# A change to a kernel

A Trainium2 kernel in raw Bass. Each change is traced through the code before it is run; then its result is given, and at the end why.

## The inputs

The reference program's inputs, by name, type and shape:

~~~text
L0_attn_x: float32 [4, 1024, 128]
L0_attn_log_A_diag: float32 [128, 16]
L0_attn_B_w: float32 [16, 128]
L0_attn_C_w: float32 [128, 16]
L0_attn_D_vec: float32 [128]
L0_ffn_ln1_w: float32 [128]
L0_ffn_ln1_b: float32 [128]
L0_ffn_ln2_w: float32 [128]
L0_ffn_ln2_b: float32 [128]
L0_ffn_conv_w: float32 [128, 1, 3]
L0_ffn_attn_w: float32 [128, 384]
L0_ffn_proj_w: float32 [128, 128]
L0_ffn_router_w: float32 [128, 4]
L0_ffn_expert_wv: float32 [4, 128, 1024]
L0_ffn_expert_proj: float32 [4, 512, 128]
~~~

## The kernel

This version passes the check below. Parts that the changes do not touch are left out, as marked.

~~~python
from contextlib import ExitStack
import numpy as np
import concourse.bass as bass
from concourse import mybir
F32 = mybir.dt.float32
BF16 = mybir.dt.bfloat16
U32 = mybir.dt.uint32
ALU = mybir.AluOpType
ACT = mybir.ActivationFunctionType
AX_X = mybir.AxisListType.X
P = 128
NB = 4
T = 1024
D = 128
S = 16
CH = 8
# ... lines 17 to 19 left out
HG = 4
KT = T // P
NE = 4
# ... lines 23 to 32 stand in the diff
HIGH = 0xFFFFF000
RATE_MAX = 1e4
SCALE = float(1.0 / np.sqrt(np.float32(HD)))
# ... lines 36 to 39 left out
C_SIN = C_COS + T
C_DS = C_SIN + T
# ... lines 42 to 45 left out
C_ONE = C_CM + CH
C_LOW = C_ONE + P
C_K = C_LOW + P
C_TI = C_K + NB * KT
C_ER = C_TI + TILES
C_P = C_ER + NE
C_ID = C_P + 1
C_IDZ = C_ID + NB * CH
C_ALL = C_IDZ + 2 * NE
def constants():
# ... lines 56 to 58 left out
    for a in range(2):
        row = 64 * a + n % 64
# ... lines 61 to 85 left out
class Chain:
    def __init__(self, eng, sem):
        self.eng, self.sem, self.base, self.n = eng, sem, 0, 0
    def done(self, ins):
        ins.then_inc(self.sem, 1)
        self.n += 1
    def sync(self):
        self.eng.wait_ge(self.sem, self.base + self.n)
    def link(self, ins):
        self.done(ins)
        self.sync()
# ... lines 97 to 106 left out
    for half in range(2):
# ... lines 108 to 114 left out
EXPU = exp_units()
def place(n, heads, h):
    return h % 2, (h - heads[0]) // 2 * n
def rows(h, k):
# ... lines 119 to 122 left out
def layer_kernel(nc, const, x, log_a, b_w, c_w, d_vec, ln1_w, ln1_b, ln2_w, ln2_b, conv_w,
                 attn_w, proj_w, router_w, expert_wv, expert_proj, out):
    ctx = ExitStack()
    with ctx:
        def sb(name, shape, dt=F32):
            return ctx.enter_context(nc.sbuf_tensor(name, shape, dt))
        def sem(name):
            return ctx.enter_context(nc.semaphore(name))
        cst = sb("cst", [P, C_COS])
        small = sb("small", [P, C_ALL - C_DS])
        def con(at, n):
            return small[:, at - C_DS:at - C_DS + n]
# ... lines 135 to 143 left out
        vecs = sb("vecs", [P, 8])
        x1 = sb("x1", [P, NB, CH, D])
        v_all = sb("v_all", [P, NB, KT, NH, VC])
        o_all = sb("o_all", [P, NB, KT, D])
        eps_t = sb("eps_t", [P, 1])
# ... lines 149 to 170 left out
        ra.at = max(ra.at, region + 8 * 4 * T * 2)
# ... lines 172 to 198 left out
        rb = Region()
        qs, ks = [], []
        for g in range(HG):
            qs.append(rb(f"qs{g}", [P, 2, T], F32R))
            ks.append(rb(f"ks{g}", [P, 2, T], F32R))
        vs = [rb(f"vs{g}", [P, KT, 4, VW]) for g in range(2)]
        pT = [rb(f"pT{n}", [P, T]) for n in range(4)]
        oT = [rb(f"oT{n}", [P, 512]) for n in range(2)]
        mx = [rb(f"mx{n}", [P, 2, 2, KT]) for n in range(2)]
        mxb = [rb(f"mxb{n}", [P, 2, 2, 4]) for n in range(2)]
# ... lines 209 to 220 stand in the diff
        scc = [rc(f"scc{u}", [P, 2, CH]) for u in range(2)]
        lmax = rc("lmax", [P, CH])
        pick = rc("pick", [P, CH, NE])
# ... lines 224 to 228 left out
        rank = rc("rank", [P, CH])
        count = rc("count", [P, NE])
        zero8 = rc("zero8", [P, CH])
# ... lines 232 to 238 stand in the diff
        jump_e = rc("jump_e", [P, NE])
        past = rc("past", [P, TILES, NE])
        past_j = rc("past_j", [P, TILES, NE])
# ... lines 242 to 265 stand in the diff
        s_set_act = sem("setup_act")
        s_set_dve = sem("setup_dve")
        s_set_pool = sem("setup_pool")
# ... lines 269 to 313 left out
        s_otr = sem("o_transposed")
        s_oca = sem("o_turned")
# ... lines 316 to 323 stand in the diff
        s_lg = sem("logits_ready")
# ... lines 325 to 361 stand in the diff
        MROW = 16 * 2
        HALF0 = sum(1 for e in EXPU if e[0] == 0)
# ... lines 364 to 379 left out
        PLACE = {p: i for i, p in enumerate(PLACES)}
# ... lines 381 to 384 left out
        AT_P = (2, 12, 23, 33)
        AT_Z = (7, 18, 29, 38)
        AT_L = (9, 20, 31, 39)
# ... lines 388 to 397 stand in the diff
            for r in range(2):
                for c in range(2):
# ... lines 400 to 405 left out
                if not first:
                    eng.dma_start(qs[g][64 * r + KR:64 * r + KM, :, :].bitcast(F32),
                                  zero2[:, :].unsqueeze(1).broadcast_to([2, 2, T])).then_inc(s_stage[g], 16)
        @block.sync
        def _(sp):
# ... lines 411 to 456 left out
            def load_experts(two):
                for e in two:
                    sp.dma_start(w_exp[:, e, 0:2 * DFF], expert_wv[e]).then_inc(s_experts, 16)
                    sp.dma_start(w_exp[:, e, 2 * DFF:WE].rearrange("p (f d) -> p f d", d=D),
# ... lines 461 to 479 left out
            sp.dma_start(h_sorted[NE * REGION:ROWS, :].rearrange("(e p) d -> p e d", p=P),
                         zrow[:, NE:2 * NE, :]).then_inc(s_zero, 16)
            sp.wait_ge(s_plan, 1)
# ... lines 483 to 519 stand in the diff
            def tp(out_, in_, k=P):
                return nc.tensor.transpose(out_, in_, ident[0:k, 0:k])
            pe.sem_inc(s_mr, MR_CREDIT)
            pe.sem_inc(s_ex, EX_CREDIT)
            for u in range(2):
                pe.sem_inc(s_vc[u], VC_CREDIT)
                pe.sem_inc(s_rope[u], ROPE_CREDIT)
            pe.sem_inc(s_oc, OC_CREDIT)
            pe.wait_ge(s_params, 16 * 8)
            tp(ps[:, 0, 0:S], bw_s[:, :], S).then_inc(s_set_pe, 1)
            pe.wait_ge(s_set_dve, 1)
            tp(ps[:, 1, 0:P], a_rep[:, :, :].rearrange("d j s -> d (j s)"))
            tp(ps[:, 1, P:2 * P], c_rep[:, :, :].rearrange("d j s -> d (j s)"))
            tp(ps[:, 2, 0:G], lg_g[:, :], G)
            tp(ps[:, 2, G:2 * G], cw_g[:, :], G).then_inc(s_set_pe, 1)
            pe.wait_ge(s_set_dve, 2)
            with pe.Fori(0, 2) as i:
                for u in range(2):
                    pe.wait_ge(s_x[u], 16 * i + 16)
                    pe.wait_ge(s_vc[u], i + VC_CREDIT)
                    for r in range(CH):
                        last = tp(ps[:, 4 * u + r // 4, (r % 4) * P:(r % 4 + 1) * P], xt[u][:, r, :])
# ... lines 542 to 645 left out
            def exp_unit(n, g, idx):
                half, j, q0, nq, heads = EXPU[idx]
# ... lines 648 to 665 left out
            def weigh(n, par, idx):
                half, j, q0, nq, heads = EXPU[idx]
# ... lines 668 to 672 left out
                if j == 0:
                    pe.wait_ge(s_oc, 2 * n + half + OC_CREDIT)
# ... lines 675 to 683 left out
            def turn_max(n, par, bank):
                pe.wait_ge(s_mg, n + 1)
                pe.sem_inc(s_mgr, 1)
                tp(ps[0:64, bank, 0:P], mxs[par][:, :, :, :, :].rearrange("p r j s t -> p (r j s t)")).then_inc(s_mt, 1)
            def turn_out(n, half, bank=5):
                pe.wait_ge(s_oc, 2 * n + half + 1 + OC_CREDIT)
# ... lines 690 to 704 left out
            def turn_o(b):
# ... lines 706 to 710 left out
                elif b < NB - 1:
                    pe.wait_ge(s_x2, b)
# ... lines 713 to 796 left out
            pe.wait_ge(s_experts, 16 * 2 * NE)
            pe.wait_ge(s_on, 2 * 4 * NB)
# ... lines 799 to 856 stand in the diff
            for u in range(2):
                act.sem_inc(s_stored[u], STORED_CREDIT)
            act.sem_inc(s_pv, PV_CREDIT)
            for g in range(HG):
                act.sem_inc(s_stage[g], STAGE_CREDIT)
            act.sem_inc(s_ot, OT_CREDIT)
            act.wait_ge(s_params, 16 * 8)
            A(lg_d[:, :], lg_d[:, :], ACT.Exp)
            A(lg_g[:, :], lg_g[:, :], ACT.Exp).then_inc(s_set_act, 1)
            act.wait_ge(s_set_dve, 2)
            A(pu[:, :], aT[:, :], ACT.Exp, scale=small[:, C_PU - C_DS:C_PU - C_DS + 1])
            for r in range(CH):
                at = C_PI - C_DS + r
                A(pi[:, r, :], aT[:, :], ACT.Exp, scale=small[:, at:at + 1])
                last = A(ph[:, r, :], aG[:, :], ACT.Exp, scale=-float(r + 1))
# ... lines 872 to 874 left out
            for i in range(2):
                for u in range(2):
                    act.wait_ge(s_xtr[u], i + 1)
                    A(xT[u][:, 0:4, :], ps[:, 4 * u, :].rearrange("p (r c) -> p r c", c=P),
                      ACT.Copy).then_inc(s_xTa[u], 1)
                for u in range(2):
                    for m in range(2):
                        act.wait_ge(s_var[u], 2 * i + m + 1)
                        src = mv[u][:, :, 1] if m == 0 else sc[u][:, 3, :]
                        A(sc[u][:, 4 * m, :], src, ACT.Sqrt, bias=eps_t[:, 0:1]).then_inc(s_sd[u], 1)
                    act.wait_ge(s_hzt[u], i + 1)
                    slots = hT[u][:, 2:T + 2].rearrange("c (p r) -> c r p", r=CH)
# ... lines 887 to 891 left out
                if i == 1:
                    for g in range(HG):
                        A(qs[g][:, :, :], cos[:, :].unsqueeze(1).broadcast_to([P, 2, T]), ACT.Identity, scale=0.0)
                        A(ks[g][:, :, :], cos[:, :].unsqueeze(1).broadcast_to([P, 2, T]), ACT.Identity, scale=0.0,
                          bias=con(C_ONE, 1)).then_inc(s_clear, 1)
                        if g == 0:
# ... lines 898 to 900 left out
                            stage(act, 0, 0, first=True)
                for u in range(2):
                    act.wait_ge(s_v[u], i + 1)
                    for h in range(2):
                        last = A(v_all[:, 2 * i + u, 4 * h:4 * h + 4, :, 0:HD],
                                 ps[:, 4 * u + h, :].rearrange("p (t h d) -> p t h d", t=4, d=HD), ACT.Copy)
                    last.then_inc(s_vc[u], 1)
            def negate_max(n, bank, first=False):
                act.wait_ge(s_mt, n + 1)
                if not first:
                    act.wait_ge(s_mrow, MROW * n)
                A(m_neg[:, :], ps[0:64, bank, 0:P], ACT.Copy, scale=-1.0).then_inc(s_mn, 1)
            def copy_out(n, half):
                units = HALF0 if half == 0 else NEU
                act.wait_ge(s_pv, NEU * n + units + PV_CREDIT)
                act.wait_ge(s_ot, 2 * n + half - 1 + OT_CREDIT)
                A(oT[half][:, :], ps[:, 4, :], ACT.Copy).then_inc(s_oc, 1)
            def beside(at):
                for b in range(NB):
                    if at == AT_O[b] + 1:
                        if b == 0:
                            act.wait_ge(s_es, NEU * (4 * NB - 2))
                        act.wait_ge(s_otr, b + 1)
# ... lines 924 to 932 stand in the diff
                          bias=vecs[:, 3:4]).then_inc(s_h2, 1)
            def exp_unit(n, k):
                half, j, q0, nq, heads = EXPU[k]
# ... lines 936 to 939 left out
                A(pT[k % 4][:, 0:w].rearrange("p (r q) -> p r q", r=2), ps[:, pair:pair + 2, 0:w // 2],
                  ACT.Exp, scale=SCALE).then_inc(s_ex, 1)
# ... lines 942 to 957 left out
            step(4 * NB, at=0)
            step(4 * NB + 1, head=False, at=NEU)
# ... lines 960 to 1010 stand in the diff
            chain = Chain(dve, s_dve)
            for u in range(2):
                dve.sem_inc(s_low[u], LOW_CREDIT)
            def merge_halves(to, stats, tmp):
                m0, m1, v0, v1 = (stats[:, :, c] for c in (1, 4, 2, 5))
                V.tensor_tensor(tmp[:, 0, :], m0, m1, ALU.add)
                V.tensor_tensor(tmp[:, 1, :], m0, m1, ALU.subtract)
                chain.link(V.tensor_tensor(tmp[:, 2, :], v0, v1, ALU.add))
                V.tensor_scalar(to[:, :, 0], tmp[:, 0, :], 0.5, None, ALU.mult)
                chain.link(V.scalar_tensor_tensor(out=tmp[:, 3, :], in0=tmp[:, 1, :], scalar=0.25,
                                                  in1=tmp[:, 1, :], op0=ALU.mult, op1=ALU.mult))
                return V.scalar_tensor_tensor(out=to[:, :, 1], in0=tmp[:, 2, :], scalar=1.0 / D,
                                              in1=tmp[:, 3, :], op0=ALU.mult, op1=ALU.add)
            V.memset(eps_t[:, :], EPS)
# ... lines 1025 to 1031 left out
            V.tensor_scalar(d_one[:, :], d_one[:, :], 1.0, None, ALU.add)
            V.tensor_copy(c_rep[:, :, :], cw_d[:, :].unsqueeze(1).broadcast_to([P, CH, S]))
# ... lines 1034 to 1062 left out
            base = chain.n
            with dve.Fori(0, 2) as i:
# ... lines 1065 to 1081 left out
                def first_moments(u):
# ... lines 1083 to 1086 left out
                    merge_halves(mv[u], st[u], hv[u]).then_inc(s_var[u], 1)
                def normalise_mixed(u):
# ... lines 1089 to 1099 left out
                    V.reciprocal(sc[u][:, 5, :], sc[u][:, 4, :]).then_inc(s_x1[u], 1)
                def convolve(u):
                    dve.wait_ge(s_hT[u], i + 1)
                    for k in range(3):
                        if k == 0:
                            ins = V.tensor_scalar(hc[u][:, :], hT[u][:, 0:T], vecs[:, 4:5], None, ALU.mult)
                        else:
                            ins = V.scalar_tensor_tensor(out=hc[u][:, :], in0=hT[u][:, k:T + k],
# ... lines 1108 to 1111 left out
                        else:
                            ins.then_inc(s_hc[u], 1)
                def turn(u, k):
# ... lines 1115 to 1120 left out
                    V.tensor_tensor(tq[k][:, :], tq[k][:, :], tr[k][:, :], ALU.add).then_inc(s_sum[k], 1)
# ... lines 1122 to 1144 left out
            def combine(n, par):
                dve.wait_ge(s_mr, NMU * (n + 1) + MR_CREDIT)
                chain.link(V.tensor_tensor(mx[par][:, :, :, 4:8], mx[par][:, :, :, 4:8], mxb[par][:, :, :, :], ALU.max))
                high, low = mxs[par][:, :, 0, :, :], mxs[par][:, :, 1, :, :]
                chain.link(V.tensor_scalar(high.bitcast(U32), mx[par][:, :, :, :].bitcast(U32), HIGH, None,
                                           ALU.bitwise_and))
                V.tensor_tensor(low, mx[par][:, :, :, :], high, ALU.subtract).then_inc(s_mg, 1)
            def normalise(n, b, eg, half, bank=5):
                dve.wait_ge(s_ot, 2 * n + half + 1 + OT_CREDIT)
                o = ps[:, bank, :].rearrange("p (t h d) -> p t h d", t=4, h=4)
                chain.link(V.reciprocal(rden[half][:, :, :], o[:, :, :, HD]))
                dst = o_all[:, b, 4 * half:4 * half + 4, 32 * eg:32 * eg + 32].rearrange(
                    "p t (h d) -> p t h d", d=HD)
                V.tensor_tensor(dst, o[:, :, :, 0:HD], rden[half][:, :, :].unsqueeze(3).broadcast_to([P, 4, 4, HD]),
                                ALU.mult).then_inc(s_on, 1)
            def step(n, g, b, tail=True):
# ... lines 1161 to 1165 left out
                        normalise(n - 2, b, (g + 2) % 4, 0, ring_bank(n, OUT_0))
                    if idx == AFTER_1 and tail:
                        normalise(n - 2, b, (g + 2) % 4, 1, ring_bank(n, OUT_1))
# ... lines 1169 to 1185 stand in the diff
            def add_and_normalise(b):
                u = b % 2
                dve.wait_ge(s_pj, b + 1)
                if b == 0:
                    V.memset(zero8[:, :], 0.0)
                    V.memset(count[:, :], 0.0)
                if b > 1:
                    dve.wait_ge(s_acc, b - 1)
# ... lines 1194 to 1206 stand in the diff
                lg = ps[:, BANK_L[b], 0:CH * NE].rearrange("p (r e) -> p r e", e=NE)
                chain.link(V.tensor_reduce(lmax[:, :], lg, AX_X, ALU.max))
                chain.link(V.tensor_tensor(pick[:, :, :], lg, lmax[:, :].unsqueeze(2).broadcast_to([P, CH, NE]),
                                           ALU.is_ge))
                chain.link(V.tensor_scalar(left[:, :], pick[:, :, 0], -1.0, 1.0, ALU.mult, ALU.add))
                for e in range(1, NE):
                    chain.link(V.tensor_tensor(pick[:, :, e], pick[:, :, e], left[:, :], ALU.mult))
                    if e < NE - 1:
                        chain.link(V.tensor_tensor(left[:, :], left[:, :], pick[:, :, e], ALU.subtract))
                V.tensor_reduce(rowc[:, :], pick[:, :, :].rearrange("p r e -> p e r"), AX_X, ALU.add
                                ).then_inc(s_rc, 1)
                for e in range(NE):
                    last = V.tensor_tensor_scan(incl[:, :, e], pick[:, :, e], zero8[:, :], 0.0, ALU.add, ALU.add)
                chain.link(last)
            def choose_rows(b):
                dve.wait_ge(s_rp, b + 1)
                chain.link(V.tensor_tensor(offs[:, :], ps[:, BANK_R[b], 0:NE], count[:, :], ALU.add))
                V.tensor_tensor(count[:, :], ps[:, BANK_R[b], NE:2 * NE], count[:, :], ALU.add)
                chain.link(V.tensor_tensor(offs[:, :], offs[:, :], con(C_ER, NE), ALU.add))
                chain.link(V.tensor_tensor(incl[:, :, :], incl[:, :, :],
                                           offs[:, :].unsqueeze(1).broadcast_to([P, CH, NE]), ALU.add))
                chain.link(V.tensor_tensor(incl[:, :, :], incl[:, :, :], pick[:, :, :], ALU.mult))
                chain.link(V.tensor_reduce(rank[:, :], incl[:, :, :], AX_X, ALU.add))
                V.tensor_copy(dest[:, b, :], rank[:, :]).then_inc(s_dest, 1)
            for at in range(AT_END):
# ... lines 1232 to 1234 left out
                for b in range(NB):
                    if at == AT_P[b]:
                        add_and_normalise(b)
                    if at == AT_L[b]:
                        pick_experts(b)
                    if at == AT_R[b]:
# ... lines 1241 to 1247 stand in the diff
            chain.link(V.tensor_scalar(offs[:, :], count[:, :], con(C_P, 1), None, ALU.add))
            V.tensor_reduce(tiles_e[:, :], above[:, :, :], AX_X, ALU.add)
            chain.link(V.tensor_tensor(last_row[:, :], offs[:, :], con(C_ER, NE), ALU.add))
            chain.link(V.tensor_scalar(tail[:, :], last_row[:, :], 1.0, None, ALU.add))
            chain.link(V.tensor_copy(cum_e[:, :], tiles_e[:, :]))
            for e in range(1, NE):
                chain.link(V.tensor_tensor(cum_e[:, e:e + 1], cum_e[:, e:e + 1], cum_e[:, e - 1:e], ALU.add))
            V.tensor_scalar(jump_e[:, :], tiles_e[:, :], -float(P), float(REGION), ALU.mult, ALU.add)
            chain.link(V.tensor_tensor(past[:, :, :], con(C_TI, TILES).unsqueeze(2).broadcast_to([P, TILES, NE]),
                                       cum_e[:, :].unsqueeze(1).broadcast_to([P, TILES, NE]), ALU.is_ge))
            chain.link(V.tensor_tensor(past_j[:, :, :], past[:, :, :],
                                       jump_e[:, :].unsqueeze(1).broadcast_to([P, TILES, NE]), ALU.mult))
            V.tensor_reduce(tile_f[:, 0, :], past[:, :, :], AX_X, ALU.add)
            chain.link(V.tensor_reduce(tile_f[:, 1, :], past_j[:, :, :], AX_X, ALU.add))
# ... lines 1262 to 1316 stand in the diff
                w = w_qkv[:, k * D:(k + 1) * D].rearrange("c (g s r a d) -> c g s r a d", s=2, r=2, a=2, d=HD // 2)
                f = w_qk[:, k * D:(k + 1) * D].rearrange("c (g r a d s) -> c g r a d s", s=2, r=2, a=2, d=HD // 2)
                o = w_rot[:, k * D:(k + 1) * D].rearrange("c (g r a d s) -> c g r a d s", s=2, r=2, a=2, d=HD // 2)
                for s in range(2):
                    for a in range(2):
                        G_.tensor_copy(f[:, :, :, a, :, s], w[:, :, s, :, a, :])
                        G_.tensor_copy(o[:, :, :, a, :, s], w[:, :, s, :, 1 - a, :])
            pool.wait_ge(s_set_act, 2)
            G_.tensor_copy(decay[:, :, :], ph[:, CH - 1, :].unsqueeze(2).broadcast_to([P, G, P])
                           ).then_inc(s_pool, 1)
            pool.wait_ge(s_pool, 2)
            G_.memset(decay[:, :, 0:1], 0.0).then_inc(s_set_pool, 1)
            with pool.Fori(0, 2) as i:
                for u in range(2):
                    pool.wait_ge(s_xtr[u], i + 1)
                    G_.tensor_tensor(xt[u][:, :, :], xt[u][:, :, :], d_one[:, :].unsqueeze(1).broadcast_to([P, CH, D]),
                                     ALU.mult).then_inc(s_xd[u], 1)
                for u in range(2):
                    pool.wait_ge(s_x1[u], i + 1)
                    G_.tensor_tensor(hz[u][:, :, :], x1[:, 2 * i + u, :, :],
                                     sc[u][:, 5, :].unsqueeze(2).broadcast_to([P, CH, D]), ALU.mult
                                     ).then_inc(s_hz[u], 1)
                for u in range(2):
                    m = 2 * i + u
                    for k in range(2):
                        pool.wait_ge(s_high[k], m + 1)
                        G_.tensor_tensor(part[k][1][:, :], tq[k][:, :], part[k][0][:, :], ALU.subtract
# ... lines 1344 to 1347 left out
            for n in range(2):
                G_.memset(vs[n][:, :, :, :].rearrange("p t h c -> p (t h c)"), 0.0).then_inc(s_vclear, 1)
            def values(n, b, g):
                pool.wait_ge(s_vclear, 2)
                G_.tensor_copy(vs[g % 2][:, :, :, 0:VC], v_all[:, b, :, 4 * g:4 * g + 4, :]
                               ).then_inc(s_vst, 1)
            for n in range(4 * NB):
                if n > 1:
# ... lines 1356 to 1391 stand in the diff
_OUTS = [((NB, T, D), "float32")]
def kernel(**inputs):
# ... lines 1394 to 1399 left out
    for name, a in [("constants", constants())] + [(n, inputs[n]) for n in _INS]:
        a = _np.ascontiguousarray(a)
        arrays[f"in_{name}_dram"] = a
        args.append(nc.dram_tensor(f"in_{name}_dram", a.shape, _mybir.dt.from_np(a.dtype), kind="ExternalInput").ap())
    for i, (shape, dtype) in enumerate(_OUTS):
        dt = _mybir.dt.from_np(_np.dtype(dtype))
        args.append(nc.dram_tensor(f"out_{i}_dram", shape, dt, kind="ExternalOutput").ap())
# ... lines 1407 to 1409 left out
~~~

## The check

Each version is built for the chip and then run in the instruction-level simulator with its race detector on. The run must end, and the outputs must be finite and agree with the reference within bounds. A version can fail by a data race, a semaphore race, a deadlock, NaN or inf, wrong values, a read of memory that it has not written, or a refusal by the build. The simulator fills memory that was never written with NaN and refuses most reads of bytes that still belong to an earlier tile.

## Change 1, to the kernel above

~~~diff
--- before.py
+++ after.py
@@ -23,10 +23,12 @@
 DFF = 512
 FT = DFF // P
 EPS = 1e-5
-TILES = NB * KT + NE
+TILES = NB * KT + NE - 1
+SLOTS = 16
 REGION = NB * T + P
 ROWS = NE * REGION + NE * P
-DI = D + 1
+DR = 2 * D + 1
+ROOT_START = float(0xDF3759DF)
 WE = 2 * DFF + FT * D
 MASKED = -1e30
 F32R = mybir.dt.float32r
@@ -209,12 +211,13 @@
         mxs = [rb(f"mxs{n}", [P, 2, 2, 2, KT]) for n in range(2)]
         m_neg = rb("m_neg", [64, P])
         rden = [rb(f"rden{n}", [P, 4, 4]) for n in range(2)]
+        w_exp_at = rb.at
         w_exp = rb("w_exp", [P, NE, WE])
+        zz = [rb(f"zz{u}", [P, CH, DR]) for u in range(2)]
         rc = Region()
         turned_c = [rc(f"turned_c{u}", [P, T]) for u in range(2)]
         x2 = [rc(f"x2{u}", [P, CH, D]) for u in range(2)]
         table_c = rc("table_c", [P, 2])
-        zz = [rc(f"zz{u}", [P, CH, DI]) for u in range(2)]
         stc = [rc(f"stc{u}", [P, CH, 6]) for u in range(2)]
         mvc = [rc(f"mvc{u}", [P, CH, 2]) for u in range(2)]
         hvc = [rc(f"hvc{u}", [P, 4, CH]) for u in range(2)]
@@ -232,7 +235,7 @@
         dest = rc("dest", [P, NB, CH], U32)
         assert rc.at <= region + 4 * 4 * T * 2
         tail = rc("tail", [P, NE], U32)
-        zrow = rc("zrow", [P, 2 * NE, DI])
+        zrow = rc("zrow", [P, 2 * NE, DR])
         above = rc("above", [P, NE, NB * KT])
         tiles_e = rc("tiles_e", [P, NE])
         cum_e = rc("cum_e", [P, NE])
@@ -242,24 +245,27 @@
         tile_f = rc("tile_f", [P, 2, TILES])
         tile_expert = rc("tile_expert", [P, TILES], U32)
         tile_row = rc("tile_row", [P, TILES], U32)
-        h_row = [rc(f"h_row{k}", [P, DI]) for k in range(4)]
+        h_row = [rc(f"h_row{k}", [P, DR]) for k in range(SLOTS)]
+        sum_row = rc("sum_row", [P, SLOTS, D])
+        st_row = rc("st_row", [P, SLOTS, 6])
+        mv_row = rc("mv_row", [P, SLOTS, 2])
+        root_row = rc("root_row", [P, SLOTS])
+        half_row = rc("half_row", [P, SLOTS])
+        try_row = rc("try_row", [P, SLOTS])
         hT_t = [rc(f"hT_t{k}", [P, P]) for k in range(2)]
         gate = [rc(f"gate{k}", [P, DFF]) for k in range(2)]
         act_v = [rc(f"act_v{k}", [P, DFF]) for k in range(2)]
         act_T = [rc(f"act_T{k}", [P, FT, P]) for k in range(2)]
         y_row = [rc(f"y_row{k}", [P, D]) for k in range(4)]
-        y_id = [rc(f"y_id{k}", [P, 1], U32) for k in range(4)]
-        yg = rc("yg", [P, NB, CH, D])
-        assert rc.at <= rb.at - 4 * NE * WE
+        assert rc.at <= w_exp_at
         ps = ctx.enter_context(nc.psum_tensor("ps", [P, 8, 512], F32))
         def banks(a, n):
             return ps[:, a:a + n, :].rearrange("p a c -> p (a c)")
         q_parts = nc.dram_tensor("q_parts", (NB, HG, 2, 2, HD, 2, T), F32, kind="Internal").ap()
         k_parts = nc.dram_tensor("k_parts", (NB, HG, 2, 2, HD, 2, T), F32, kind="Internal").ap()
-        h_sorted = nc.dram_tensor("h_sorted", (ROWS, DI), F32, kind="Internal").ap()
-        y_rows = nc.dram_tensor("y_rows", (NB * T + 2 * NE * P, D), F32, kind="Internal").ap()
+        h_sorted = nc.dram_tensor("h_sorted", (ROWS, DR), F32, kind="Internal").ap()
         x_v = x.rearrange("b (p r) d -> b p r d", r=CH)
-        out_v = out.rearrange("b (p r) d -> b p r d", r=CH)
+        out_rows = out.rearrange("b t d -> (b t) d")
         s_params = sem("params_loaded")
         s_weights = sem("weights_loaded")
         s_experts = sem("experts_loaded")
@@ -316,8 +322,6 @@
         s_pj = sem("projected")
         s_x2 = sem("x2_ready")
         s_acc = sem("x1_x2_summed")
-        s_varc = sem("variance2_ready")
-        s_sdc = sem("deviation2_ready")
         s_zz = sem("zz_ready")
         s_zt = sem("zz_transposed")
         s_h2 = sem("h2_turned")
@@ -325,37 +329,30 @@
         s_rc = sem("rows_counted")
         s_rp = sem("ranks_ready")
         s_dest = sem("rows_chosen")
-        s_varf = [sem(f"variance3_ready{u}") for u in range(2)]
-        s_sdf = [sem(f"deviation3_ready{u}") for u in range(2)]
         s_scat = [sem(f"tokens_scattered{u}") for u in range(2)]
         s_plan = sem("tiles_planned")
         s_tail = sem("tails_cleared")
         s_zrow = sem("zeros_ready")
-        s_ysc = sem("expert_out_released")
-        s_id = sem("token_numbers_kept")
         s_aT = sem("activations_transposed")
         s_aTc = sem("activations_turned")
         s_zero = sem("spare_rows_cleared")
-        s_hrow = [sem(f"tokens_loaded{k}") for k in range(4)]
+        s_hrow = [sem(f"tokens_loaded{k}") for k in range(SLOTS)]
         s_tT = sem("tokens_transposed")
         s_hTt = sem("tokens_turned")
+        s_mom = sem("row_moments_ready")
+        s_root = sem("row_roots_ready")
+        s_row = sem("rows_normalised")
+        s_last = sem("last_rows_normalised")
         s_gv = sem("gate_value_ready")
         s_sg = sem("gate_silu_ready")
         s_av = sem("activations_ready")
         s_yy = sem("expert_out_ready")
         s_yr = sem("expert_out_copied")
-        s_yst = [sem(f"expert_out_stored{k}") for k in range(4)]
-        s_yg = [sem(f"expert_out_loaded{u}") for u in range(2)]
-        s_fin = [sem(f"sum_ready{u}") for u in range(2)]
-        s_res = [sem(f"result_ready{u}") for u in range(2)]
-        s_nb = [sem(f"shift_ready{u}") for u in range(2)]
-        s_resa = [sem(f"result_ready_act{u}") for u in range(2)]
-        s_out = [sem(f"result_stored{u}") for u in range(2)]
+        s_yst = [sem(f"expert_out_stored{k}") for k in range(SLOTS)]
         block = ctx.enter_context(nc.Block())
         VC_CREDIT = ROPE_CREDIT = LOW_CREDIT = 1
         STORED_CREDIT = 16
         MR_CREDIT, EX_CREDIT, PV_CREDIT, OC_CREDIT, OT_CREDIT = 2, 2, 4, 1, 2
-        OUT_CREDIT, RES_CREDIT = 16, 1
         NMU, NEU = len(MAXU), len(EXPU)
         STAGE = 16 * 14
         STAGE_CREDIT = 16 * 2
@@ -388,10 +385,12 @@
         AT_R = (11, 22, 34, 40)
         AT_END = 41
         BANK_O, BANK_P, BANK_L, BANK_R = (6, 6, 6, 0), (6, 6, 6, 2), (6, 6, 6, 4), (7, 7, 7, 5)
-        def tile_turn(k, slot):
-            if isinstance(k, int):
-                return 16 * (k // 4 + 1)
-            return 4 * (k - slot) + 16
+        GROUPS = [range(k, k + 4) for k in range(0, TILES - 3, 4)]
+        GROUPS = GROUPS + [range(GROUPS[-1].stop, TILES)]
+        ROOT_STEPS = 13
+        GROUP_OF = {k: i for i, t in enumerate(GROUPS) for k in t}
+        def loaded(k):
+            return 16 * (k // SLOTS + 1)
         def stage(eng, b, g, first=False):
             q_g = q_parts[b].rearrange("g r j d s t -> g r (j d) (s t)")
             k_g = k_parts[b].rearrange("g r j d s t -> g r j d (s t)")
@@ -483,37 +482,19 @@
             for e in range(NE):
                 row = sp.value_load(tail[0:1, e:e + 1], min_val=0, max_val=ROWS - P)
                 sp.dma_start(h_sorted[bass.ds(row, P), :], zrow[:, e, :]).then_inc(s_tail, 16)
-            rows = [sp.value_load(tile_row[0:1, k:k + 1], min_val=0, max_val=ROWS - P) for k in range(4)]
             sp.wait_ge(s_zero, 16)
             sp.wait_ge(s_tail, 16 * NE)
             for u in range(2):
                 sp.wait_ge(s_scat[u], 16 * 2 * CH)
-            for k in range(4):
-                sp.dma_start(h_row[k][:, :], h_sorted[bass.ds(rows[k], P), :]).then_inc(s_hrow[k], 16)
-            def load_tile(k, slot):
-                sp.wait_ge(s_tT, k - 3)
-                sp.wait_ge(s_id, k - 3)
-                row = sp.value_load(tile_row[0:1, bass.ds(k, 1)], min_val=0, max_val=ROWS - P)
-                sp.dma_start(h_row[slot][:, :], h_sorted[bass.ds(row, P), :]).then_inc(s_hrow[slot], 16)
-            with sp.Fori(1, TILES // 4) as m:
-                for j in range(4):
-                    load_tile(4 * m + j, j)
-            for k in range(4):
-                sp.wait_ge(s_yst[k], tile_turn(TILES - 4 + k, k))
-            for i in range(2):
-                for u in range(2):
-                    b = 2 * i + u
-                    if i > 0:
-                        sp.wait_ge(s_yg[u], 16 * i)
-                    sp.dma_start(yg[:, b, :, :], y_rows[b * T:(b + 1) * T, :].rearrange("(p r) d -> p r d", r=CH)
-                                 ).then_inc(s_yg[u], 16)
-            with sp.Fori(0, 2) as i:
-                for u in range(2):
-                    sp.wait_ge(s_res[u], i + 1 + RES_CREDIT)
-                    sp.wait_ge(s_resa[u], i + 1 + RES_CREDIT)
-                    sp.dma_start(out_v[2 * i + u], zz[u][:, :, 0:D]).then_inc(s_out[u], 16)
-            for u in range(2):
-                sp.wait_ge(s_out[u], 32 + OUT_CREDIT)
+            for k in range(TILES):
+                row = sp.value_load(tile_row[0:1, k:k + 1], min_val=0, max_val=ROWS - P)
+                if k >= SLOTS:
+                    sp.wait_ge(s_tT, k - SLOTS + 1)
+                    sp.wait_ge(s_yr, k - SLOTS + 1)
+                    sp.wait_ge(s_yst[k % SLOTS], loaded(k - SLOTS))
+                sp.dma_start(h_row[k % SLOTS][:, :], h_sorted[bass.ds(row, P), :]).then_inc(s_hrow[k % SLOTS], 16)
+            for k in range(TILES - SLOTS, TILES):
+                sp.wait_ge(s_yst[k % SLOTS], loaded(k))
         @block.tensor
         def _(pe):
             mm = nc.tensor.matmul
@@ -799,58 +780,48 @@
             pe.wait_ge(s_dest, NB)
             HBANK, YBANK = 6, 7
             def expert(k):
-                return pe.value_load(tile_expert[0:1, bass.ds(k, 1)], min_val=0, max_val=NE - 1)
-            def turn_tile(k, s4):
-                pe.wait_ge(s_hrow[s4], tile_turn(k, s4))
-                if not isinstance(k, int) or k > 0:
+                return pe.value_load(tile_expert[0:1, k:k + 1], min_val=0, max_val=NE - 1)
+            def turn_tile(k):
+                pe.wait_ge(s_hrow[k % SLOTS], loaded(k))
+                if k > 0:
                     pe.wait_ge(s_hTt, k)
-                tp(ps[:, HBANK, 0:P], h_row[s4][:, 0:D]).then_inc(s_tT, 1)
-            def up(k, s2, first=False):
-                e = expert(k)
+                tp(ps[:, HBANK, 0:P], h_row[k % SLOTS][:, 0:D]).then_inc(s_tT, 1)
+            def up(k):
+                e, s2 = expert(k), k % 2
                 pe.wait_ge(s_hTt, k + 1)
-                if not first:
+                if k > 1:
                     pe.wait_ge(s_av, k - 1)
                 for v in range(2):
                     mm(ps[:, 2 * s2 + v, :], hT_t[s2][:, :], w_exp[:, e, v * DFF:(v + 1) * DFF],
                        start=True, stop=True).then_inc(s_gv, 1)
-            def turn_activations(k, s2, first=False):
+            def turn_activations(k):
+                s2 = k % 2
                 pe.wait_ge(s_av, k + 1)
-                if not first:
+                if k > 1:
                     pe.wait_ge(s_aTc, k - 1)
                 for f in range(FT):
                     last = tp(ps[:, 4 + s2, f * P:(f + 1) * P], act_v[s2][:, f * P:(f + 1) * P])
                 last.then_inc(s_aT, 1)
-            def down(k, s2, first=False):
+            def down(k):
                 e = expert(k)
                 pe.wait_ge(s_aTc, k + 1)
-                if not first:
+                if k > 0:
                     pe.wait_ge(s_yr, k)
                 for f in range(FT):
                     at = 2 * DFF + f * D
-                    last = mm(ps[:, YBANK, 0:D], act_T[s2][:, f, :], w_exp[:, e, at:at + D],
+                    last = mm(ps[:, YBANK, 0:D], act_T[k % 2][:, f, :], w_exp[:, e, at:at + D],
                               start=(f == 0), stop=(f == FT - 1))
                 last.then_inc(s_yy, 1)
-            def work(k, j, start=4):
-                up(k, j % 2, first=(start < 2))
-                turn_tile(k + 1, (j + 1) % 4)
-                if start > 0:
-                    turn_activations(k - 1, (j + 1) % 2, first=(start < 3))
-                if start > 1:
-                    down(k - 2, j % 2, first=(start < 3))
-            turn_tile(0, 0)
-            for k in range(4):
-                work(k, k, k)
-            with pe.Fori(1, TILES // 4 - 1) as m:
-                for j in range(4):
-                    work(4 * m + j, j)
-            for j in range(3):
-                work(TILES - 4 + j, j)
-            up(TILES - 1, 1)
-            turn_activations(TILES - 2, 0)
-            down(TILES - 3, 1)
-            turn_activations(TILES - 1, 1)
-            down(TILES - 2, 0)
-            down(TILES - 1, 1)
+            turn_tile(0)
+            for k in range(TILES + 2):
+                if k < TILES:
+                    up(k)
+                if k + 1 < TILES:
+                    turn_tile(k + 1)
+                if 0 < k <= TILES:
+                    turn_activations(k - 1)
+                if k > 1:
+                    down(k - 2)
         @block.scalar
         def _(act):
             A = nc.scalar.activation
@@ -924,9 +895,6 @@
                         if b > 1:
                             act.wait_ge(s_lg, b - 1)
                         A(turned_c[b % 2][:, :], banks(BANK_O[b], 2), ACT.Copy).then_inc(s_oca, 1)
-                    if at == AT_P[b] + 4:
-                        act.wait_ge(s_varc, b + 1)
-                        A(scc[b % 2][:, 0, :], mvc[b % 2][:, :, 1], ACT.Sqrt, bias=eps_t[:, 0:1]).then_inc(s_sdc, 1)
                     if at == AT_Z[b] + 1:
                         act.wait_ge(s_zt, b + 1)
                         A(turned_c[b % 2][:, :], banks(BANK_O[b], 2), ACT.Identity, scale=vecs[:, 2:3],
@@ -960,51 +928,32 @@
             copy_out(4 * NB - 1, 1)
             for at in range(LAST, AT_END + 1):
                 beside(at)
-            def turned(k, s2, first=False):
+            def turned(k):
                 act.wait_ge(s_tT, k + 1)
-                if not first:
+                if k > 1:
                     act.wait_ge(s_gv, 2 * (k - 1))
-                A(hT_t[s2][:, :], ps[:, 6, 0:P], ACT.Identity, scale=vecs[:, 2:3], bias=vecs[:, 3:4]
+                A(hT_t[k % 2][:, :], ps[:, 6, 0:P], ACT.Identity, scale=vecs[:, 2:3], bias=vecs[:, 3:4]
                   ).then_inc(s_hTt, 1)
-            def silu(k, s2, first=False):
+            def silu(k):
                 act.wait_ge(s_gv, 2 * k + 1)
-                if not first:
+                if k > 1:
                     act.wait_ge(s_av, k - 1)
-                A(gate[s2][:, :], ps[:, 2 * s2, :], ACT.Silu).then_inc(s_sg, 1)
-            def activations_turned(k, s2, first=False):
+                A(gate[k % 2][:, :], ps[:, 2 * (k % 2), :], ACT.Silu).then_inc(s_sg, 1)
+            def activations_turned(k):
                 act.wait_ge(s_aT, k + 1)
-                if not first:
+                if k > 1:
                     act.wait_ge(s_yy, k - 1)
-                A(act_T[s2][:, :, :].rearrange("p f t -> p (f t)"), ps[:, 4 + s2, :], ACT.Copy
+                A(act_T[k % 2][:, :, :].rearrange("p f t -> p (f t)"), ps[:, 4 + k % 2, :], ACT.Copy
                   ).then_inc(s_aTc, 1)
-            def work(k, j, start=4):
-                silu(k, j % 2, first=(start < 2))
-                turned(k + 1, (j + 1) % 2, first=(start < 1))
-                if start > 0:
-                    activations_turned(k - 1, (j + 1) % 2, first=(start < 3))
             A(table_c[:, 0:1], eps_t[:, 0:1], ACT.Silu)
-            turned(0, 0, first=True)
-            for k in range(4):
-                work(k, k, k)
-            with act.Fori(1, TILES // 4 - 1) as m:
-                for j in range(4):
-                    work(4 * m + j, j)
-            for j in range(3):
-                work(TILES - 4 + j, j)
-            silu(TILES - 1, 1)
-            activations_turned(TILES - 2, 0)
-            activations_turned(TILES - 1, 1)
-            A(table_c[:, 1:2], eps_t[:, 0:1], ACT.Sqrt)
-            with act.Fori(0, 2) as i:
-                for u in range(2):
-                    act.wait_ge(s_varf[u], i + 1)
-                    A(scc[u][:, 0, :], mvc[u][:, :, 1], ACT.Sqrt, bias=eps_t[:, 0:1]).then_inc(s_sdf[u], 1)
-                    act.wait_ge(s_nb[u], i + 1)
-                    act.wait_ge(s_out[u], 16 * i + OUT_CREDIT)
-                    for r in range(CH // 2, CH):
-                        last = A(zz[u][:, r, 0:D], x2[u][:, r, :], ACT.Identity, scale=scc[u][:, 1, r:r + 1],
-                                 bias=hvc[u][:, 0, r:r + 1])
-                    last.then_inc(s_resa[u], 1)
+            turned(0)
+            for k in range(TILES + 1):
+                if k < TILES:
+                    silu(k)
+                if k + 1 < TILES:
+                    turned(k + 1)
+                if k > 0:
+                    activations_turned(k - 1)
         @block.vector
         def _(dve):
             V = nc.vector
@@ -1169,17 +1118,23 @@
                 combine(n, g % 2)
             for n in range(4 * NB):
                 step(n, n % HG, (n - 2) // HG, tail=(n > 1))
-            def moments(u, signal):
+            def inverse_root(y, var, half, t):
+                chain.link(V.tensor_scalar(half, var, EPS, None, ALU.add))
+                chain.link(V.tensor_scalar(y.bitcast(U32), half.bitcast(U32), 1, None, ALU.logical_shift_right))
+                V.tensor_scalar(half, half, 0.5, None, ALU.mult)
+                chain.link(V.tensor_scalar(y.bitcast(U32), y.bitcast(U32), -1.0, ROOT_START, ALU.mult, ALU.add))
+                for _ in range(3):
+                    chain.link(V.tensor_tensor(t, y, y, ALU.mult))
+                    chain.link(V.tensor_tensor(t, t, half, ALU.mult))
+                    chain.link(V.scalar_tensor_tensor(out=y, in0=t, scalar=1.5, in1=y, op0=ALU.subtract, op1=ALU.mult))
+            def moments(u):
                 for r in range(CH):
                     last = V.bn_stats(stc[u][:, r, :], x2[u][:, r, :])
                 chain.link(last)
-                merge_halves(mvc[u], stc[u], hvc[u]).then_inc(signal, 1)
-            def normal(u, signal, slots=CH):
-                chain.link(V.reciprocal(scc[u][:, 1, :], scc[u][:, 0, :]))
-                if slots < CH:
-                    V.scalar_tensor_tensor(out=hvc[u][:, 0, :], in0=mvc[u][:, :, 0], scalar=-1.0,
-                                           in1=scc[u][:, 1, :], op0=ALU.mult, op1=ALU.mult).then_inc(s_nb[u], 1)
-                for r in range(slots):
+                chain.link(merge_halves(mvc[u], stc[u], hvc[u]))
+            def normal(u, signal):
+                inverse_root(scc[u][:, 1, :], mvc[u][:, :, 1], hvc[u][:, 0, :], hvc[u][:, 1, :])
+                for r in range(CH):
                     last = V.tensor_scalar(zz[u][:, r, 0:D], x2[u][:, r, :], mvc[u][:, r, 0:1],
                                            scc[u][:, 1, r:r + 1], ALU.subtract, ALU.mult)
                 last.then_inc(signal, 1)
@@ -1194,13 +1149,11 @@
                 V.tensor_tensor(x2[u][:, :, :], x1[:, b, :, :],
                                 banks(BANK_P[b], 2).rearrange("p (r d) -> p r d", d=D), ALU.add).then_inc(s_x2, 1)
                 dve.wait_ge(s_x2, b + 1)
-                moments(u, s_varc)
+                moments(u)
                 if b > 1:
                     dve.wait_ge(s_scat[u], 16 * CH * (b // 2))
-                V.tensor_copy(zz[u][:, :, D:DI].bitcast(U32),
+                V.tensor_copy(zz[u][:, :, 2 * D:DR].bitcast(U32),
                               con(C_ID + b * CH, CH).unsqueeze(2))
-                dve.wait_ge(s_sdc, b + 1)
-                dve.wait_ge(s_varc, b + 1)
                 normal(u, s_zz)
             def pick_experts(b):
                 dve.wait_ge(s_lg, b + 1)
@@ -1241,7 +1194,7 @@
                         choose_rows(b)
                 if at == AT_R[2]:
                     chain.link(V.memset(zrow[:, :, :], 0.0))
-                    V.tensor_copy(zrow[:, :, D:DI].bitcast(U32), con(C_IDZ, 2 * NE).unsqueeze(2)
+                    V.tensor_copy(zrow[:, :, 2 * D:DR].bitcast(U32), con(C_IDZ, 2 * NE).unsqueeze(2)
                                   ).then_inc(s_zrow, 1)
             V.tensor_tensor(above[:, :, :], count[:, :].unsqueeze(2).broadcast_to([P, NE, NB * KT]),
                             con(C_K, NB * KT).unsqueeze(1).broadcast_to([P, NE, NB * KT]), ALU.is_gt)
@@ -1262,55 +1215,68 @@
             V.tensor_scalar(tile_expert[:, :], tile_f[:, 0, :], float(NE - 1), None, ALU.min)
             V.scalar_tensor_tensor(out=tile_row[:, :], in0=con(C_TI, TILES), scalar=float(P), in1=tile_f[:, 1, :],
                                    op0=ALU.mult, op1=ALU.add).then_inc(s_plan, 1)
-            def weigh_values(k, s2, first=False):
+            def weigh_values(k):
+                s2 = k % 2
                 dve.wait_ge(s_gv, 2 * k + 2)
                 dve.wait_ge(s_sg, k + 1)
-                if not first:
+                if k > 1:
                     dve.wait_ge(s_aT, k - 1)
                 V.tensor_tensor(act_v[s2][:, :], ps[:, 2 * s2 + 1, :], gate[s2][:, :], ALU.mult
                                 ).then_inc(s_av, 1)
-            def keep_numbers(k, s4, first=False):
-                dve.wait_ge(s_hrow[s4], tile_turn(k, s4))
-                if not first:
-                    dve.wait_ge(s_yst[s4], tile_turn(k, s4) - 16)
-                V.tensor_copy(y_id[s4][:, :], h_row[s4][:, D:DI].bitcast(U32)).then_inc(s_id, 1)
-            def copy_y(k, s4, first=False):
+            def add_residual(k):
+                slot = k % SLOTS
                 dve.wait_ge(s_yy, k + 1)
-                if not first:
-                    dve.wait_ge(s_yst[s4], tile_turn(k, s4) - 16)
-                V.tensor_copy(y_row[s4][:, :], ps[:, 7, 0:D]).then_inc(s_yr, 1)
-            for k in range(8):
-                weigh_values(k, k % 2, first=(k < 2))
-                keep_numbers(k, k % 4, first=(k < 4))
+                if k >= SLOTS:
+                    dve.wait_ge(s_row, k - SLOTS + 1)
+                V.tensor_tensor(sum_row[:, slot, :], ps[:, 7, 0:D], h_row[slot][:, D:2 * D], ALU.add
+                                ).then_inc(s_yr, 1)
+                dve.wait_ge(s_yr, k + 1)
+                chain.link(V.bn_stats(st_row[:, slot, :], sum_row[:, slot, :]))
+                V.bn_aggr(mv_row[:, slot, :], st_row[:, slot, :]).then_inc(s_mom, 1)
+            def root_step(group, i):
+                at = slice(group[0] % SLOTS, group[0] % SLOTS + len(group))
+                y, half, t = root_row[:, at], half_row[:, at], try_row[:, at]
+                if i == 0:
+                    dve.wait_ge(s_mom, group[-1] + 1)
+                    chain.link(V.tensor_scalar(half, mv_row[:, at, 1], EPS, None, ALU.add))
+                elif i == 1:
+                    chain.link(V.tensor_scalar(y.bitcast(U32), half.bitcast(U32), 1, None, ALU.logical_shift_right))
+                elif i == 2:
+                    chain.link(V.tensor_scalar(half, half, 0.5, None, ALU.mult))
+                elif i == 3:
+                    chain.link(V.tensor_scalar(y.bitcast(U32), y.bitcast(U32), -1.0, ROOT_START, ALU.mult, ALU.add))
+                elif i % 3 == 1:
+                    chain.link(V.tensor_tensor(t, y, y, ALU.mult))
+                elif i % 3 == 2:
+                    chain.link(V.tensor_tensor(t, t, half, ALU.mult))
+                else:
+                    ins = V.scalar_tensor_tensor(out=y, in0=t, scalar=1.5, in1=y, op0=ALU.subtract, op1=ALU.mult)
+                    if i < ROOT_STEPS - 1:
+                        chain.link(ins)
+                    else:
+                        ins.then_inc(s_root, 1)
+            def finish_row(k):
+                slot = k % SLOTS
+                dve.wait_ge(s_root, GROUP_OF[k] + 1)
+                V.tensor_scalar(sum_row[:, slot, :], sum_row[:, slot, :], mv_row[:, slot, 0:1],
+                                root_row[:, slot:slot + 1], ALU.subtract, ALU.mult).then_inc(s_last, 1)
+            for k in range(TILES + 2):
+                if k < TILES:
+                    weigh_values(k)
                 if k > 1:
-                    copy_y(k - 2, (k - 2) % 4, first=(k - 2 < 4))
-            with dve.Fori(2, TILES // 4) as m:
-                for j in range(4):
-                    weigh_values(4 * m + j, j % 2)
-                    keep_numbers(4 * m + j, j)
-                    copy_y(4 * m + j - 2, (j + 2) % 4)
-            copy_y(TILES - 2, 2)
-            copy_y(TILES - 1, 3)
-            F_CHAIN = 8
-            base = chain.base + chain.n
-            with dve.Fori(0, 2) as i:
-                chain.base, chain.n = base + F_CHAIN * i, 0
-                for u in range(2):
-                    dve.wait_ge(s_resa[u], i + RES_CREDIT)
-                    dve.wait_ge(s_fin[u], i + 1)
-                    moments(u, s_varf[u])
-                    dve.wait_ge(s_out[u], 16 * i + OUT_CREDIT)
-                    dve.wait_ge(s_sdf[u], i + 1)
-                    dve.wait_ge(s_varf[u], i + 1)
-                    normal(u, s_res[u], CH // 2)
-                assert chain.n == F_CHAIN, chain.n
+                    add_residual(k - 2)
+                for group in GROUPS[:-1]:
+                    turn = k - 2 - group[-1]
+                    if turn > 0:
+                        for i in range(5 * turn - 5, min(5 * turn, ROOT_STEPS)):
+                            root_step(group, i)
+            for i in range(ROOT_STEPS):
+                root_step(GROUPS[-1], i)
+            for k in GROUPS[-1]:
+                finish_row(k)
         @block.gpsimd
         def _(pool):
             G_ = nc.gpsimd
-            for u in range(2):
-                pool.sem_inc(s_out[u], OUT_CREDIT)
-                pool.sem_inc(s_res[u], RES_CREDIT)
-                pool.sem_inc(s_resa[u], RES_CREDIT)
             G_.memset(v_all[:, :, :, :, :].rearrange("p b t h c -> p (b t h c)"), 1.0).then_inc(s_pool, 1)
             pool.wait_ge(s_weights, 16 * 10)
             for k in range(2):
@@ -1356,36 +1322,37 @@
                     pool.wait_ge(s_pv, NEU * (n - 1) + PV_CREDIT)
                 values(n, n // HG, n % HG)
             for b in range(NB):
-                if b > 0:
-                    pool.wait_ge(s_x2, b)
-                    G_.tensor_tensor(x1[:, b - 1, :, :], x1[:, b - 1, :, :], x2[(b - 1) % 2][:, :, :], ALU.add
-                                     ).then_inc(s_acc, 1)
+                pool.wait_ge(s_x2, b + 1)
+                if b > 1:
+                    pool.wait_ge(s_scat[b % 2], 16 * CH * (b // 2))
+                G_.tensor_tensor(zz[b % 2][:, :, D:2 * D], x1[:, b, :, :], x2[b % 2][:, :, :], ALU.add
+                                 ).then_inc(s_acc, 1)
+                pool.wait_ge(s_acc, b + 1)
                 pool.wait_ge(s_dest, b + 1)
                 pool.wait_ge(s_zz, b + 1)
                 for r in range(CH):
                     G_.indirect_dma_start(
                         out=h_sorted, out_offset=bass.IndirectOffsetOnAxis(ap=dest[:, b, r:r + 1], axis=0),
                         in_=zz[b % 2][:, r, :], in_offset=None).then_inc(s_scat[b % 2], 16)
-            pool.wait_ge(s_x2, NB)
-            G_.tensor_tensor(x1[:, NB - 1, :, :], x1[:, NB - 1, :, :], x2[(NB - 1) % 2][:, :, :], ALU.add
-                             ).then_inc(s_acc, 1)
-            def scatter_tile(k, s4):
-                pool.wait_ge(s_id, k + 1)
-                pool.wait_ge(s_yr, k + 1)
-                pool.sem_inc(s_ysc, 1)
-                G_.indirect_dma_start(out=y_rows, out_offset=bass.IndirectOffsetOnAxis(ap=y_id[s4][:, 0:1], axis=0),
-                                      in_=y_row[s4][:, :], in_offset=None).then_inc(s_yst[s4], 16)
-            with pool.Fori(0, TILES // 4) as m:
-                for j in range(4):
-                    scatter_tile(4 * m + j, j)
-            pool.wait_ge(s_acc, NB)
-            with pool.Fori(0, 2) as i:
-                for u in range(2):
-                    pool.wait_ge(s_yg[u], 16 * (i + 1))
-                    pool.wait_ge(s_res[u], i + RES_CREDIT)
-                    pool.wait_ge(s_resa[u], i + RES_CREDIT)
-                    G_.tensor_tensor(x2[u][:, :, :], yg[:, 2 * i + u, :, :], x1[:, 2 * i + u, :, :], ALU.add
-                                     ).then_inc(s_fin[u], 1)
+            def finish_row(k):
+                slot = k % SLOTS
+                pool.wait_ge(s_root, GROUP_OF[k] + 1)
+                G_.tensor_scalar(sum_row[:, slot, :], sum_row[:, slot, :], mv_row[:, slot, 0:1],
+                                 root_row[:, slot:slot + 1], ALU.subtract, ALU.mult).then_inc(s_row, 1)
+            def scatter_tile(k):
+                slot = k % SLOTS
+                if k in GROUPS[-1]:
+                    pool.wait_ge(s_last, k - GROUPS[-1][0] + 1)
+                else:
+                    pool.wait_ge(s_row, k + 1)
+                G_.indirect_dma_start(out=out_rows,
+                                      out_offset=bass.IndirectOffsetOnAxis(ap=h_row[slot][:, 2 * D:DR].bitcast(U32), axis=0),
+                                      in_=sum_row[:, slot, :], in_offset=None, bounds_check=NB * T - 1,
+                                      oob_is_err=False).then_inc(s_yst[slot], 16)
+            for k in range(TILES):
+                if k not in GROUPS[-1]:
+                    finish_row(k)
+                scatter_tile(k)
 _INS = ["L0_attn_x", "L0_attn_log_A_diag", "L0_attn_B_w", "L0_attn_C_w", "L0_attn_D_vec", "L0_ffn_ln1_w",
         "L0_ffn_ln1_b", "L0_ffn_ln2_w", "L0_ffn_ln2_b", "L0_ffn_conv_w", "L0_ffn_attn_w", "L0_ffn_proj_w",
         "L0_ffn_router_w", "L0_ffn_expert_wv", "L0_ffn_expert_proj"]
~~~

### Trace

1. Hunks in order.
 - Constants: TILES 36→35, SLOTS=16, DR=257, ROOT_START.
 - Space: `zz` moves from `rc` to `rb` after `w_exp`. `zrow` and `h_row` widen, with 16 row slots. `sum_row`, `st_row`, `mv_row`, `root_row`, `half_row` and `try_row` are new; `yg`, `y_id` and `y_rows` go.
 - Semaphores: s_mom, s_root, s_row and s_last arrive; s_hrow and s_yst become 16 each.
 - SP: unrolled loads and no final stores. PE and ACT: unrolled, same banks; Sqrt work leaves ACT.
 - DVE: `inverse_root`, `add_residual`, `root_step`, `finish_row`. Pool: the residual goes into `zz[D:2D]`, then `finish_row` and a scatter straight into `out_rows`.

2. Are 35 tiles enough? The sum of ceil(c/128) over four experts with 4096 tokens is at most floor(4604/128)=35. The minimum is 32, so at most 3 tiles are unused. An unused tile's row is 4·4224+128·(k−total), at most 16896+256, inside the 512 spare rows cleared under s_zero. C_ER moves with TILES; the filling of `constants()` is left out.

3. Space. `rc` without `zz` holds about 17.8 KB up to `dest`, below the asserted 32768. `zrow` adds 8224, planning about 2.5 KB, `h_row` 16448, `sum_row` 8192, and the expert buffers and `y_row` about 15.4 KB: roughly 69 KB. `w_exp_at` is past the 65536 bytes of qs/ks plus pT (16384) and more, so the assert holds. `rb` grows by 16512 bytes; `cst` and the widths in `ra` are left out, so no full total can be formed.

4. `zz` producers. DVE writes 0:D and column 2D, waiting `s_scat[u]` at 128 for b=2,3. Pool writes D:2D after s_x2≥b+1 and the same s_scat wait. The columns are disjoint. The scatter follows s_acc≥b+1, s_dest≥b+1 and s_zz≥b+1, so all 257 columns are written. Does x2 reuse stay guarded? DVE at b=2 waits s_acc≥1, now met by acc(0), which read x2[0]; b=3 waits 2, met by acc(1). Pool reaches acc(1) after s_dest≥1, given at AT_R[0]=11, before DVE's b=3 at 33. No cycle. The dropped final acc(3) is covered, since acc(3) now precedes scatter 3.

5. `inverse_root` sign. 0xDF3759DF is the usual 0x5F3759DF plus the sign bit, so y0 is negative. Each pass computes (t−1.5)·y, flipping the sign: positive, negative, positive after three. The U32 arithmetic runs in fp32: for var near 1 the result is about 0xBF77xxxx, positive and below 2^32, rounded to 256 units, a relative seed shift near 1e-5. Error goes 3e-2, 2e-3, 5e-6, then fp32 level. The shift is a bit operation with a raw immediate, as the Trainium skill's page on DVE scalar operands and raw-bit mode describes. The unlinked `half*0.5` is followed by two linked instructions before its reader; it is not the adjacent read-after-write that is measured stale. `chain.link(merge_halves(...))` replaces the s_varc wait, and s_sdc has no Sqrt left to guard.

6. SP loads. k=0..15 go out after s_zero, s_tail and s_scat=256. k=16 waits s_tT≥1, s_yr≥1, s_yst[0]≥16. k=34 waits s_tT≥19, s_yr≥19, s_yst[2]≥32. This covers the transpose, the residual read and the scatter's offset read of the old slot. The final waits for k=19..34 want 32 on slots 3..15 and 48 on slots 0..2, matching two and three scatters.

7. PE and ACT. up(2) waits s_av≥1, and weigh_values(0) had waited silu(0), so banks 0 and 1 are free. turn_activations(2) waits s_aTc≥1; down(1) waits s_yr≥1 for bank 7; turn_tile(1) waits s_hTt≥1 for bank 6. turned(2) waits s_gv≥2, and activations_turned(2) waits s_yy≥1. These are the old guards with k>1 or k>0 for `first`. The first expert(0) load follows the s_hrow[0] wait, which itself follows s_plan. The last trips, k=35 and 36, do ta(34), down(33), down(34).

8. GROUPS is eight fours, 0–31, then 32–34. Group 0 (last 3): turn 1 at k=6 does steps 0–4, k=7 does 5–9, k=8 does 10–12; turn 4 gives range(15,13), empty. Step 0 waits s_mom≥4, and add_residual(4) has just run. Group 7: turns at k=34, 35, 36, and the loop ends at 36, so it finishes. Group 8 runs afterwards with s_mom≥35, giving s_root=9.

9. Could slot recycling deadlock? load(16) needs scatter(0), hence s_root≥1 at DVE k=8. In general load(k) needs a root finished by DVE k−8 at the latest. PE asks for tile k in its trip k−1. add_residual(31), at DVE k=33, needs s_row≥16, rooted at k=20. No cycle.

10. Is `sum_row[slot]` rewritten under the old scatter? add_residual(16) waits only s_row≥1, which does not cover the DMA's read. It also waits s_yy≥17, which follows turn_tile(16), s_hrow[0]≥32, and SP's s_yst[0]≥16. The order is transitive and closes. `root_row` of slots 0–3: pool's finish_row reads are done by add_residual(19)'s s_row≥4, before group 4's step 0 at k=22.

11. Add and moments. `tensor_tensor(ps, h_row)` takes one PSUM input, which is legal. bn_stats waits s_yr≥k+1, and bn_aggr is linked after bn_stats. Its [P,6] input yields mean and variance. Padding rows give finite values.

12. Pool. `finish_row` uses SBUF operands only, after s_root. The same-engine s_row wait precedes the scatter; for 32–34 s_last≥1..3 does. Offsets in `h_row[:,2D:DR]` landed under PE's s_hrow wait, inherited through s_yy and s_root. Real ids are b·T+p·8+r, the layout of the old y_rows view and of out. Padding ids addressed the spare rows from 4096 up, so bounds 4095 drops them. The simulator's handling of dropped rows is not shown. All 4096 rows of out are written once, before SP's last waits.

13. Builder limits. PE now makes 70 value loads against about 24, and SP 39. Semaphores grow by about 8 net. The Trainium skill gives the 256 semaphores on the core, of which some are reserved; the full count and the register handling are not printed, so neither shows a failure.

14. Weighing. No race, cycle or wrong value was found. The riskiest new access is the overwrite of `sum_row` against the scatter of tile k−16, closed by `sp.wait_ge(s_yst[k % SLOTS], loaded(k - SLOTS))`. Among what remains are the unprinted SBUF total and the register count, which would be build refusals. The forecast is a pass.

Verdict before the run: it passes the check (chance of passing: 79 in 100).

### Result

The version passed the check. It also gave the right result on a Trainium2 chip.

## Why change 1 passed

A near version failed with a semaphore race:

~~~text
SemaphoreRace: DVE (I-13910) increments semaphore 219:rows_normalised from 30 to 31 and is not ordered after Pool (I-14270)'s wait for it >= 20, which can be met by Pool (I-14267) (incremented it to 20) and also by this update: on hardware the wait may pass after either.
~~~

From that version to this one:

~~~diff
--- before.py
+++ after.py
@@ -343,4 +343,5 @@
         s_root = sem("row_roots_ready")
         s_row = sem("rows_normalised")
+        s_last = sem("last_rows_normalised")
         s_gv = sem("gate_value_ready")
         s_sg = sem("gate_silu_ready")
@@ -1259,6 +1260,5 @@
                 dve.wait_ge(s_root, GROUP_OF[k] + 1)
                 V.tensor_scalar(sum_row[:, slot, :], sum_row[:, slot, :], mv_row[:, slot, 0:1],
-                                root_row[:, slot:slot + 1], ALU.subtract, ALU.mult).then_inc(s_row, 1)
-            steps = []
+                                root_row[:, slot:slot + 1], ALU.subtract, ALU.mult).then_inc(s_last, 1)
             for k in range(TILES + 2):
                 if k < TILES:
@@ -1266,11 +1266,11 @@
                 if k > 1:
                     add_residual(k - 2)
-                    for group, i in steps[:5]:
-                        root_step(group, i)
-                    steps = steps[5:]
-                    if k - 2 == GROUPS[GROUP_OF[k - 2]][-1]:
-                        steps += [(GROUPS[GROUP_OF[k - 2]], i) for i in range(ROOT_STEPS)]
-            for group, i in steps:
-                root_step(group, i)
+                for group in GROUPS[:-1]:
+                    turn = k - 2 - group[-1]
+                    if turn > 0:
+                        for i in range(5 * turn - 5, min(5 * turn, ROOT_STEPS)):
+                            root_step(group, i)
+            for i in range(ROOT_STEPS):
+                root_step(GROUPS[-1], i)
             for k in GROUPS[-1]:
                 finish_row(k)
@@ -1342,5 +1342,8 @@
             def scatter_tile(k):
                 slot = k % SLOTS
-                pool.wait_ge(s_row, k + 1)
+                if k in GROUPS[-1]:
+                    pool.wait_ge(s_last, k - GROUPS[-1][0] + 1)
+                else:
+                    pool.wait_ge(s_row, k + 1)
                 G_.indirect_dma_start(out=out_rows,
                                       out_offset=bass.IndirectOffsetOnAxis(ap=h_row[slot][:, 2 * D:DR].bitcast(U32), axis=0),
~~~

The riskiest place is the count that releases each output scatter. Pool normalises rows 0 to 31 and DVE normalises rows 32 to 34, on two engines at once. Here Pool's `finish_row` alone increments `s_row`. DVE's ends in `.then_inc(s_last, 1)`, and the scatter waits `s_last` for 1, 2, 3 on the last group. Each count has one producer, so each value names one set of finished rows.

In the near version DVE's `finish_row` also incremented `s_row`. The message shows it: DVE's step from 30 to 31 is not ordered after Pool's wait for 20, which Pool's own increment to 20 meets. The code explains why 20 is the first open value: SP's load of tile 34 waits for the scatter of tile 18 on `s_yst[2]`, and Pool issues that scatter after its wait for 19, so DVE's last rows come after that wait. DVE's own last slot wait, `dve.wait_ge(s_row, k - SLOTS + 1)` with k=34, is also for 19, but it orders DVE only after Pool's increment to 19. Nothing orders DVE after the wait for 20 or after Pool's increment to 20. With early DVE increments, Pool's wait for k+1 could pass before `finish_row(k)` completed, and the DMA could read a half-normalised `sum_row`; that on a chip is not run.

The deciding rule is the message's: a wait must not be open to an increment that is ordered neither after it nor after the increments that it counted. The Trainium skill's GPSIMD page adds that consumers are gated by the completion semaphore. The rewritten `root_step` schedule yields the same steps in the same trips.

The trace in hindsight. The forecast was right. Steps 8 to 10 carry most of it: the root schedule, the absence of a cycle and slot reuse. Step 12 names `s_row` and "for 32–34 s_last≥1..3 does", but never asks who else increments `s_row`, which is the risk the near version exposes; step 14 ranks the `sum_row` overwrite instead. Recounted: 35 tiles, final waits of 32 and 48, s_row≥19 at k=34, 70 and 24 value loads on PE, 39 on SP, net 8 semaphores. Step 12's token ids rest on left-out constants. The pass settles the doubts over the SBUF total, registers and dropped out-of-bounds rows for this build; the chip run also gave the right result.

To carry over. When work counted by one semaphore is split between two engines, check that no increment from the second engine can meet a wait meant for the first ahead of the increments that the wait counts; here a separate semaphore per engine keeps each count unambiguous.
